# A change to a kernel

A Trainium2 kernel in raw Bass. Each change is traced through the code before it is run; then its result is given, and at the end why.

## The inputs

The reference program's inputs, by name, type and shape:

~~~text
L0_attn_x: float32 [1, 1024, 256]
L0_attn_Wq: float32 [16, 256, 16]
L0_attn_bq: float32 [16, 16]
L0_attn_Wk: float32 [16, 256, 16]
L0_attn_bk: float32 [16, 16]
L0_attn_Wv: float32 [16, 256, 16]
L0_attn_bv: float32 [16, 16]
L0_attn_Wo: float32 [256, 256]
L0_attn_bo: float32 [256]
L0_ffn_router_w: float32 [32, 256]
L0_ffn_router_b: float32 [32]
L0_ffn_gate_w: float32 [32, 192, 256]
L0_ffn_up_w: float32 [32, 192, 256]
L0_ffn_down_w: float32 [32, 256, 192]
L0_ffn_shared_gate_w: float32 [192, 256]
L0_ffn_shared_up_w: float32 [192, 256]
L0_ffn_shared_down_w: float32 [256, 192]
L1_attn_wq: float32 [256, 256]
L1_attn_wk: float32 [256, 256]
L1_attn_wv: float32 [256, 256]
L1_attn_wo: float32 [256, 256]
L1_ffn_w_norm: float32 [256]
L1_ffn_w_router: float32 [256, 32]
L1_ffn_w_gate: float32 [32, 256, 176]
L1_ffn_w_up: float32 [32, 256, 176]
L1_ffn_w_down: float32 [32, 176, 256]
L1_ffn_sw_gate: float32 [256, 704]
L1_ffn_sw_up: float32 [256, 704]
L1_ffn_sw_down: float32 [704, 256]
L1_ffn_w_shared_gate: float32 [256, 1]
~~~

## The kernel

This version passes the check below. Parts that the changes do not touch are left out, as marked.

~~~python
import numpy as np
import concourse.bass as bass
from concourse import mybir
from contextlib import ExitStack
F32 = mybir.dt.float32
BF16 = mybir.dt.bfloat16
I32 = mybir.dt.int32
U32 = mybir.dt.uint32
ALU = mybir.AluOpType
ACT = mybir.ActivationFunctionType
AX = mybir.AxisListType
P = 128
T = 1024
NT = T // P
D = 256
KD = D // P
H = 16
DH = D // H
HG = 4
NG = H // HG
CH = 512
NC = T // CH
TPC = CH // P
E = 32
K = 4
# ... lines 26 to 28 left out
BIG = 1.0e30
# ... lines 30 to 37 left out
NPROD = 7
KQ = NPROD * DH
NSH = 2
KX = KQ + NSH
# ... lines 42 to 44 left out
HALF = P // 2
# ... lines 46 to 49 left out
SHARED_AT = (0, NC * (SFULL[0] + 1))
# ... lines 51 to 68 left out
def uses(g, ring):
    return g // ring + 1
def rows_before(i):
    return min(i, NROWT - 1) + 1
def turn_before(i):
    return min(2 * i + 1, i + LAG)
def copy_before(i):
    return min(2 * i + 1, i + LAG)
GATES_AT = D
W = D + K
RANKS, LISTS = 0, 1
PHASES = ((0, 0), (0, 1), (1, 0), (1, 1), (2, 0), (3, 0), (2, 1), (3, 1))
NPH = len(PHASES)
HEAD_START = 2
def steps_of(c):
    if c == 0:
        return list(range(TPC))
    return [b for x in range(TPC) for b in (x, TPC + x)]
STEPS = [(n, g, c, b) for n, (g, c) in enumerate(PHASES) for b in steps_of(c)]
NSTEP = len(STEPS)
PHASE_AT = [next(st for st, x in enumerate(STEPS) if x[0] == n) for n in range(NPH)] + [NSTEP]
TURN_STEP = 3
def max_units():
    units = []
    for i in range(NT):
        if i >= TPC:
            units += [(0, i, hh, 1, 0, CH) for hh in range(HG)]
        w = (i % TPC + 1) * P
        n = {1: 4, 2: 2, 3: 1, 4: 1}[w // P]
        units += [(1, i, hh, n, (i // TPC) * CH, w) for hh in range(0, HG, n)]
    return units
# ... lines 100 to 105 stand in the diff
PB = 3
OWN_AHEAD = 6
LATE_K = {4: (6, 0), 7: (6, 1), 10: (7, 0), 13: (7, 1)}
DEALT = ((((0, 1),), 0, 4), (((1, 0),), 3, 4), (((1, 1),), 4, 13), (((2, 0), (3, 0), (2, 1)), 13, 29), (((3, 1),), 29, 37))
ROWS_BEHIND = ((0, 1),)
ROWS_AT = {(1, 0): 5, (1, 1): 13, (2, 0): 18, (3, 0): 21, (2, 1): 29, (3, 1): 37}
ROWS_BY_ACT = 2
FRONT_AT = {(6, 4): (("yT", 0, 0), ("yT", 0, 1)), (6, 6): (("proj", 0, 0),), (6, 7): (("proj", 0, 1),),
            (7, 6): (("fT", 0, 0), ("fT", 0, 1)), (7, 7): (("logits", 0, 0),)}
def schedule():
    def maxima(g, c):
        return [("max", g, u) for u in range(CHUNK_UNITS[0] * c, CHUNK_UNITS[c])]
    out = maxima(0, 0) + [("rows", 0, 0)] + maxima(0, 1)[:OWN_AHEAD]
    dealt = [[] for _ in range(NSTEP + HEAD_START)]
    for phases, first, last in DEALT:
        units = [x for g, c in phases for x in maxima(g, c)[OWN_AHEAD if (g, c) == (0, 1) else 0:]]
        for q, x in enumerate(units):
            dealt[first + q * (last - first) // len(units)].append(x)
        if phases[-1] in ROWS_BEHIND:
            dealt[last - 1].append(("rows",) + phases[-1])
    for st in range(NSTEP + HEAD_START):
        n, s = (STEPS[st][0], st - PHASE_AT[STEPS[st][0]]) if st < NSTEP else (NPH, st - NSTEP)
        more = dealt[st] + [("rows", g, c) for (g, c), at in ROWS_AT.items() if at == st]
        if s == TURN_STEP and n >= 1:
            more.append(("turn", n - 1, 0))
        more += FRONT_AT.get((n, s), ())
        for p in range(2):
            if st < NSTEP:
                out.append(("score", st, p))
            out += more[:1]
            more = more[1:]
        if st >= HEAD_START:
            out.append(("weigh", st - HEAD_START))
# ... lines 139 to 143 left out
UNITS = [x for x in SCHEDULE if x[0] not in ("score", "weigh")] + list(REAR)
UNIT_NO = {x: n for n, x in enumerate(UNITS)}
def emptier(x):
    if x[0] == "rows":
        return "maxT"
    return "turn_act" if x in (("yT", 1, 0), ("fT", 1, 0)) else "unit_out"
EMPTIED = [(emptier(x), sum(emptier(z) == emptier(x) for z in UNITS[:n + 1])) for n, x in enumerate(UNITS)]
DIAGONAL = [b >= TPC * c for _, _, c, b in STEPS]
def masked_steps(st):
    return sum(DIAGONAL[:st + 1])
NORMS = (("attention0a", TPC), ("attention0b", TPC), ("experts0b", 2), ("attention1", TPC), ("experts1b", TPC), ("sum1", NT))
NORMED = {name: sum(t for _, t in NORMS[:n]) for n, (name, _) in enumerate(NORMS)}
DVE_NORMS = (("experts0a", TPC), ("experts0b", 2), ("attention1", TPC))
DVE_NORMED = {name: sum(t for _, t in DVE_NORMS[:n]) for n, (name, _) in enumerate(DVE_NORMS)}
# ... lines 158 to 167 left out
UP_ORDER = (tuple(range(NC * (SFULL[0] + 1))), (0, 1, 2, 3, 5, 4) + tuple(range(6, NC * (SFULL[1] + 1))))
# ... lines 169 to 174 left out
class Chain:
    def __init__(self, eng, sem):
        self.eng, self.sem, self.n = eng, sem, 0
    def step(self, ins):
        self.n += 1
        ins.then_inc(self.sem, 1)
    def wait(self, back=0):
# ... lines 182 to 184 left out
    def link(self, ins):
        self.step(ins)
        self.wait()
def build(nc, a, out):
    ctx = ExitStack()
    with ctx:
        sems = {}
        def S(name):
            if name not in sems:
                sems[name] = ctx.enter_context(nc.semaphore(name))
            return sems[name]
        def left(L, m, j, part):
            who, those = ("pool", POOL_PARTS) if (m, j) in POOL_PARTS else ("dve", DVE_PARTS)
            return S(f"left{part}_{who}"), len(those) * L + those.index((m, j)) + 1
        def max_rows(eng, L, g, c):
            for j in range(NSH):
                eng.dma_start(QA[KQ + j:KQ + j + 1, HG * g:HG * (g + 1), c * CH:(c + 1) * CH],
                              mT[HG * j:HG * (j + 1), c * CH:(c + 1) * CH]).then_inc(S(f"max_rows{L}_{c}"), 16)
        def take_part(eng, L, m, j, part):
            eng.wait_ge(S(f"parts_p{part}_{L}"), 2 * m + j + 1)
            q = qkf(m, j)
            eng.tensor_tensor(q if part == 1 else by_rows(part_of(m, j, 2)), q, by_rows(part_of(m, j, part - 1)),
                              ALU.subtract)\
               .then_inc(left(L, m, j, part)[0], 1)
        def sb(name, shape, dt=F32):
# ... lines 210 to 214 left out
        xT = sb("xT", [P, KD, T])
# ... lines 216 to 218 left out
        mask_q = sb("mask_q", [P, P], BF16)
        before = sb("before", [P, P], BF16)
# ... lines 221 to 230 left out
        w_qkv = sb("w_qkv", [P, 3, KD, D])
        w_o = sb("w_o", [P, KD, D])
        bias_qkv = sb("bias_qkv", [P, 3, KD])
        bias_o2 = sb("bias_o2", [1, 2, D])
        cos_t = sb("cos_t", [P, T])
        sin_t = sb("sin_t", [P, T])
        V = sb("V", [P, NT, H, 32])
        w_sgu = sb("w_sgu", [P, KD, 2 * SHARED[1]])
        w_sdn = sb("w_sdn", [P, SFULL[1] + 1, D])
        w_rt = sb("w_rt", [P, KD, E + 1])
        b_rt = sb("b_rt", [P, E])
        w_nm = sb("w_nm", [P, D])
        QA = sb("QA", [P, H, T], BF16)
        KA = sb("KA", [P, H, T], BF16)
        X = sb("X", [P, 10240])
        bias_parts = X[0:3 * 32, 7168:7168 + D].bitcast(BF16)
        bias_left = X[0:1, 7424:7424 + 2 * D]
        bias_mid = X[0:1, 7936:7936 + D].bitcast(BF16)
        def by_rows(t):
            return t.rearrange("p (c n) -> p c n", n=D)
        qk_first = w_sgu[:, :, :].rearrange("p k n -> p (k n)")[:, 0:2 * T].rearrange("p (j c n) -> p j c n", j=2, n=D)
        parts_first = X[:, 7168:10240].bitcast(BF16).rearrange("p (j r t) -> p j r t", j=2, r=PARTS)
        parts_k = sb("parts_k", [P, PARTS, T], BF16)
        parts_q = w_sdn[:, :, :].rearrange("p c n -> p (c n)").bitcast(BF16).rearrange("p (r t) -> p r t", r=PARTS)
        def qkf(m, j):
            return xn[:, TPC * j:TPC * (j + 1), 0:D] if m else qk_first[:, j, :, :]
        def part_of(m, j, part):
            return (parts_first[:, j, part, :], (parts_q, parts_k)[j][:, part, :])[m]
        probs = X[:, 0:PB * 2048].rearrange("p (n h t) -> p n h t", n=PB, h=HG)
        pv_sb = X[:, PB * 2048:PB * 2048 + 1024].rearrange("p (n t) -> p n t", n=2)
        y = hb
        swapped = X[:, 0:2 * T].rearrange("p (a t) -> p a t", a=2)
# ... lines 263 to 268 stand in the diff
        mT = sb("mT", [NSH * HG, T], BF16)
        QAf = QA[:, :, :].rearrange("p h t -> p (h t)").bitcast(F32)
        acts = (hb[:, :, :].rearrange("p t n -> p (t n)"), QAf)
        KAf = KA[:, :, :].rearrange("p h t -> p (h t)").bitcast(F32)
        erows = X[:, 0:OUT_RING * D].rearrange("p (r n) -> p r n", r=OUT_RING)
        rowsT_all = QAf.rearrange("p (k n) -> p k n", k=KD)
        rowsT_ring = X[:, 1024:2048].rearrange("p (r k n) -> p r k n", r=RING, k=KD)
        def rowsT(L, i):
            return rowsT_all[:, :, i * P:(i + 1) * P] if L == 0 else rowsT_ring[:, i % RING, :, :]
        diags = (parts_k[:, :, :].rearrange("p r t -> p (r t)").bitcast(F32), X[:, 3072:3584])
        def gate_diag(x, k):
            n = (K * x + k) * P
            return diags[0][:, n:n + P] if x < PARTS else diags[1][:, k * P:(k + 1) * P]
        eact = X[:, 2048:3072].rearrange("p (r n) -> p r n", r=RING)
        esilu = X[:, 3072:4096].rearrange("p (r n) -> p r n", r=RING)
        ssilu = X[:, 3072:4096].rearrange("p (r n) -> p r n", r=2)
        shout = X[:, 4096:6144].rearrange("p (t n) -> p t n", t=NT)
        Vall = V[:, :, :, :].rearrange("p a b c -> p (a b c)")
        sums = [[t.rearrange("p (t n) -> p t n", t=NT) for t in (Vall[:, 2048:4096], X[:, 8192:10240], Vall[:, 0:2048], last)]
                for last in (hb[:, :, :].rearrange("p t n -> p (t n)"), X[:, 6144:8192])]
        onehot = X[:, 8192:9216].rearrange("p (t k e) -> p t k e", t=NT, k=K)
        prod = X[:, 9216:10240].rearrange("p (t k e) -> p t k e", t=NT, k=K)
        Vf = V[:, :, :, :].rearrange("p a b c -> p (a b c)")
        w_ex = KAf[:, 0:ROW_RING * EW].rearrange("p (r n) -> p r n", r=ROW_RING)
        w_rest = X[:, 6144:6144 + ROW_RING // 2 * D].rearrange("p (r n) -> p r n", r=ROW_RING // 2)
        rows = Vf[:, 0:ROW_RING * D].rearrange("p (r n) -> p r n", r=ROW_RING)
        at_place = Vf[:, 0:2048].bitcast(BF16).rearrange("p (t k n) -> p t k n", t=NT, k=K)
        token_parts = Vf[:, 2048:2048 + NT * K * NROWT].bitcast(BF16).rearrange("p (t k a n) -> p t k a n", t=NT, k=K, a=2)
        in_tile = X[:, 9216:9728].bitcast(BF16).rearrange("p (t k n) -> p t k n", t=NT, k=K)
        empty = sb("empty", [P, D])
        lane = sb("lane", [P, 1])
        minus_half = sb("minus_half", [P, NT])
# ... lines 301 to 355 left out
        ps = ctx.enter_context(nc.psum_tensor("ps", [P, 8, CH], F32))
        block = ctx.enter_context(nc.Block())
        @block.sync
        def _(sp):
            xt = a["x"].rearrange("(t p) d -> p t d", p=P)
            for n in range(NC):
# ... lines 362 to 387 left out
            for L in range(2):
# ... lines 389 to 394 left out
                for x in range(NSH):
                    sp.dma_start(KA[KQ + x:KQ + x + 1, :, :], ones[:, :]).then_inc(S("k_ones"), 16)
                for m in range(KD):
                    for e in range(2):
                        g = 2 * m + e
                        for j, part in COPY_ORDER[m]:
                            dst, those = ((QA, Q_PARTS), (KA, K_PARTS))[j]
                            if part < 2:
                                sp.wait_ge(S(f"parts_p{part + 1}_{L}"), 2 * m + j + 1)
                            else:
                                sp.wait_ge(*left(L, m, j, 2))
                            for r in range(NPROD):
                                if those[r] == part:
                                    sp.dma_start(dst[r:KQ:NPROD, HG * g:HG * (g + 1), :],
                                                 part_of(m, j, part)[GP * e:GP * (e + 1), :])\
                                      .then_inc(S(f"qa_rows{L}_{g}"), 16)
                for n, (g, c) in enumerate(PHASES):
# ... lines 412 to 425 left out
                    if (g, c) == (2, 0):
                        for x in range(2, NG):
                            sp.wait_ge(S(f"qa_rows{L}_{x}"), 16 * 2 * NPROD)
# ... lines 429 to 472 left out
                for i in range(NTILE[L]):
                    if L == 0 and i == W_FIRST:
                        sp.wait_ge(S(f"rows_{W_FIRST - 1}"), 16)
                    if L == 1 and i == ROW_RING:
                        for n in range(NC):
# ... lines 478 to 486 left out
                for k, dst in enumerate(sums[L]):
# ... lines 488 to 491 left out
                    for n in range(NC if k == K - 1 else 1):
                        w = NT // (NC if k == K - 1 else 1)
                        sp.dma_start(dst[:, n * w:(n + 1) * w, :],
                                     outs[L][k * T + n * w * P:k * T + (n + 1) * w * P, :].rearrange("(t p) d -> p t d", p=P))\
                          .then_inc(S(f"sum_in_{k}_{n}"), 16)
# ... lines 497 to 501 left out
        def _(pool):
# ... lines 503 to 509 left out
            for t in (identf, identb, mask_q):
# ... lines 511 to 529 left out
            ch.step(pool.affine_select(out=mask_q[:, :], in_=mask_q[:, :], compare_op=ALU.is_ge, fill=-BIG,
# ... lines 531 to 534 left out
                ch.step(pool.affine_select(out=upto[:, x, :], in_=upto[:, x, :], compare_op=ALU.is_ge, fill=0.0,
                                           base=x - 1, pattern=[[1, E]], channel_multiplier=-1))
            for j in range(QW):
                ch.link(pool.iota(q_no[QR * j:QR * (j + 1), :], pattern=[[0, 1]], base=j, channel_multiplier=QW,
                                  allow_small_or_imprecise_dtypes=True))
            ch.wait()
            pool.memset(empty[:, 0:1], 0.0).then_inc(S("consts"), 1)
            pool.wait_ge(S("consts"), 1)
            def root(name, dst, t0, t1):
                pool.wait_ge(S("root_in"), ROOTS.index(name) + 1)
                pool.tensor_tensor(dst[:, t0:t1], rs_sq[:, t0:t1], minus_half[:, t0:t1], ALU.pow).then_inc(S("root_out"), 1)
                pool.wait_ge(S("root_out"), ROOTS.index(name) + 1)
            for n in range(NC):
                root(f"front{n}", rstd, TPC * n, TPC * (n + 1))
            for L in range(2):
                if L == 1:
                    pool.wait_ge(S("e_down"), NTILE[0])
                if L == 0:
                    ch.link(pool.memset(V[:, :, :, DH + 1:], 0.0))
                    pool.memset(V[:, :, :, DH:DH + 1], 1.0).then_inc(S("v_pad"), 1)
                else:
                    pool.wait_ge(*left(1, 0, 1, 2))
                    for j in range(2):
                        pool.wait_ge(S("qk_sb1"), (2 + j + 1) * NC)
                        ch.step(pool.tensor_tensor(by_rows(cos_late), qkf(1, j), by_rows(cos_t[:, :]), ALU.mult))
                        pool.wait_ge(S("swapped"), j + 1)
                        ch.link(pool.tensor_tensor(by_rows(swapped_late[:, j, :]), by_rows(swapped_late[:, j, :]),
                                                   by_rows(sin_t[:, :]), ALU.mult))
                        pool.tensor_tensor(qkf(1, j), by_rows(cos_late), by_rows(swapped_late[:, j, :]), ALU.add)\
                            .then_inc(S("roped"), 1)
                        pool.wait_ge(S("roped"), 2 + j + 1)
# ... lines 566 to 571 stand in the diff
                    if not DIAGONAL[st]:
                        continue
                    if st in (2, 3):
                        take_part(pool, L, 1, st - 2, 2)
                    off = b * P - c * CH
                    block_p = probs[:, st % PB, :, off:off + P]
                    pool.wait_ge(S(f"exp{L}"), 2 * st + 2)
                    pool.affine_select(out=block_p, in_=block_p, compare_op=ALU.is_ge, fill=0.0, base=0,
                                       pattern=[[0, HG], [1, P]], channel_multiplier=-1).then_inc(S(f"masked{L}"), 1)
                pool.wait_ge(S(f"unit{L}"), UNIT_NO["proj", 1, 1] + 1)
                root(f"tail{L}", rstd, TPC, NT)
                root(f"tail{L}_again", rstd, TPC, NT)
                if L == 1:
                    root("tail1_rms", msq, TPC, NT)
                f = SFULL[L]
                if L == 0:
                    pool.memset(ones_f, 1.0).then_inc(S("zero_rest"), 1)
                    pool.wait_ge(S("zero_rest"), 1)
                pool.memset(acts[L][HALF:P, f * T:(f + 1) * T], 0.0).then_inc(S("zero_rest"), 1)
                pool.memset(w_sdn[HALF:P, f, :], 0.0).then_inc(S("zero_rest"), 1)
                for x in range(2):
                    no = HALF * (1 - x)
                    pool.memset(eact[no:no + HALF, x::2, P:2 * P], 0.0).then_inc(S("zero_rest"), 1)
                def rows_in(i):
                    g = NROWT * L + i
                    if i >= ROW_RING:
                        pool.wait_ge(S("e_tr"), g - ROW_RING + 1)
                    pool.indirect_dma_start(
                        out=rows[:, g % ROW_RING, :], out_offset=None, in_=token_rows[L],
                        in_offset=bass.IndirectOffsetOnAxis(ap=row_of_slot[L][:, i:i + 1], axis=0),
                        bounds_check=T - 1, oob_is_err=False).then_inc(S(f"rows_{g % ROW_RING}"), 16)
# ... lines 603 to 610 left out
                if L == 0:
                    pool.wait_ge(S("span"), 1)
                    ch.link(pool.tensor_copy(seg_n, count_i))
                    ch.link(pool.tensor_scalar(seg_n, seg_n, 1.0, has, ALU.add, ALU.mult))
                    pool.tensor_scalar(upto_n[:, :], upto[:, :, :].rearrange("p a e -> p (a e)"), seg_n, None, ALU.mult)\
                        .then_inc(S("upto"), 1)
                    ch.step(pool.tensor_scalar(span[:, 1:2], span[:, 1:2], 1.0, None, ALU.add))
                    ch.link(pool.tensor_copy(first_q, span_i[:, 0:1]))
                    pool.wait_ge(S("seg_range"), 1)
                    ch.link(pool.tensor_scalar(q_less, seg_range[:, 0:1], float(-QW), first_q, ALU.mult, ALU.add))
# ... lines 621 to 628 left out
                pool.wait_ge(S("rows_out"), 16 * NC * (L + 1))
# ... lines 630 to 643 left out
        def _(pe):
# ... lines 645 to 647 left out
            def transposes(src, ready):
                for n in range(NC):
# ... lines 650 to 655 left out
            for L in range(2):
# ... lines 657 to 660 left out
                def qk_product(u, k):
# ... lines 662 to 664 left out
                    elif k == 0:
                        pe.wait_ge(S(f"v_sb{L}"), 2 * (u - 4) + 2)
                    mm = pe.matmul(ps[:, 4 + u % 4, :], w_qkv[:, j, k, m * P:(m + 1) * P],
                                   xT[:, k, n * CH:(n + 1) * CH], start=(k == 0), stop=(k == KD - 1))
                    if k == KD - 1:
                        mm.then_inc(S(f"qk_ps{L}"), 1)
                def qk_unit(u):
                    for k in range(KD):
                        qk_product(u, k)
                for u in range(4):
                    qk_unit(u)
                for i in range(NT):
                    pe.wait_ge(S(f"qk_sb{L}"), i // 2 + 1)
                    dst = ps[:, 4 + i // 2, i % 2 * D:(i % 2 + 1) * D]
                    for k in range(KD):
                        mm = pe.matmul(dst, xT[:, k, i * P:(i + 1) * P], w_qkv[:, 2, k, :],
                                       start=(k == 0), stop=(k == KD - 1))
                    mm.then_inc(S(f"v_ps{L}"), 1)
                for u in range(4, 8 if L == 1 else 6):
                    qk_unit(u)
                def bank_of(x):
                    return UNIT_NO[x] % RB
                def out_of(x):
                    by, n = EMPTIED[UNIT_NO[x]]
                    return S(f"{by}{L}"), n
                def unit(x):
                    n = UNIT_NO[x]
                    bank = bank_of(x)
                    if n >= RB:
                        pe.wait_ge(*out_of(UNITS[n - RB]))
                    if x[0] == "max":
                        _, g, u = x
                        _, i, h0, nh, s0, w = MAX_UNITS[u]
                        for j in range(nh):
# ... lines 699 to 706 stand in the diff
                        _, g, c = x
                        pe.wait_ge(S(f"neg_max{L}"), PHASES.index((g, c)) + 1)
                        for i in range(TPC):
                            mm = pe.matmul(ps[0:NSH * HG, bank, i * P:(i + 1) * P],
                                           nb[:, TPC * c + i, :, :].rearrange("p a h -> p (a h)"), identb[:, :],
                                           start=True, stop=True)
                    elif x[0] == "turn":
                        pe.wait_ge(S(f"pv_sb{L}"), x[1] + 1)
                        for i in range(TPC):
                            mm = pe.transpose(ps[:, bank, i * P:(i + 1) * P], pv_sb[:, x[1] % 2, i * P:(i + 1) * P],
                                              identf[:, :])
                    elif x[0] == "yT":
                        _, c, k = x
                        pe.wait_ge(*out_of(("turn", PHASES.index((NG - 1, c)), 0)))
                        for i in range(TPC):
                            mm = pe.transpose(ps[:, bank, i * P:(i + 1) * P], y[:, TPC * c + i, k * P:(k + 1) * P], identf[:, :])
                    elif x[0] == "proj":
                        _, c, j = x
                        pe.wait_ge(*out_of(("yT", c, 0)))
                        pe.wait_ge(*out_of(("yT", c, 1)))
                        pe.wait_ge(S("w_o"), 16 * (L + 1))
                        if L == 0:
                            pe.wait_ge(S("bias_parts"), 2)
                            pe.matmul(ps[:, bank, :], ones[0:3 * 32, :], bias_parts, start=True, stop=False)
                        for z in range(2):
                            i = TPC * c + 2 * j + z
                            for k in range(KD):
                                mm = pe.matmul(ps[:, bank, z * D:(z + 1) * D], xT[:, k, i * P:(i + 1) * P], w_o[:, k, :],
                                               start=(k == 0 and L == 1),
                                               stop=(k == KD - 1 and (L == 1 or z == 1)))
                    elif x[0] == "fT":
                        _, c, k = x
# ... lines 739 to 747 left out
                    else:
                        _, c, _ = x
# ... lines 750 to 752 left out
                        for i in range(TPC):
                            for k in range(KD):
                                mm = pe.matmul(ps[:, bank, i * NR[L]:(i + 1) * NR[L]],
                                               xT[:, k, (TPC * c + i) * P:(TPC * c + i + 1) * P], w_rt[:, k, 0:NR[L]],
                                               start=(k == 0), stop=(k == KD - 1))
                    mm.then_inc(S(f"unit{L}"), 1)
                def scores(st, p):
                    _, g, c, b = STEPS[st]
                    off = max(0, b * P - c * CH)
                    if b == 0 and p == 0:
                        pe.wait_ge(S(f"max_rows{L}_{c}"), 16 * NSH * (g + 1))
                    if st >= 1:
                        pe.wait_ge(S(f"exp{L}"), 2 * st + p - 1)
                    for x in range(2):
                        h = HG * g + 2 * p + x
                        mm = pe.matmul(ps[:, 4 + 2 * p + x, off:CH], KA[0:KX, h, b * P:(b + 1) * P],
                                       QA[0:KX, h, c * CH + off:(c + 1) * CH], start=True, stop=True)
                    mm.then_inc(S(f"sc{L}"), 1)
                def weigh(st):
                    n, g, c, b = STEPS[st]
                    off = max(0, b * P - c * CH)
                    pe.wait_ge(S(f"exp{L}"), 2 * st + 2)
                    if DIAGONAL[st]:
                        pe.wait_ge(S(f"masked{L}"), masked_steps(st))
                    if b == 0 and n >= 1:
                        pe.wait_ge(S(f"pv_sb{L}"), n)
                    for x in range(HG):
                        mm = pe.matmul(ps[32 * x:32 * x + 32, RB, off:CH], V[:, b, HG * g + x, :],
                                       probs[:, st % PB, x, off:CH], start=(b == 0), stop=(b == TPC * (c + 1) - 1))
                    mm.then_inc(S(f"pv{L}"), 1)
                for x in SCHEDULE:
                    if x[0] == "max" and x[2] == 0:
                        pe.wait_ge(S(f"qa_rows{L}_{x[1]}"), 16 * 2 * NPROD)
                    if x == ("score", 0, 0):
                        pe.wait_ge(S(f"v_sb{L}"), NT)
                        pe.wait_ge(S("v_pad"), 1 + 2 * L)
                        pe.wait_ge(S(f"qk_sb{L}"), 2 * KD * NC)
# ... lines 790 to 799 left out
                def shared_up(u, those=(0, 1), ks=range(KD)):
# ... lines 801 to 805 left out
                    for x in those:
                        col = (x * SFULL[L] + j if j < SFULL[L] else 2 * SFULL[L]) * P
                        for k in ks:
                            mm = pe.matmul(ps[:, up_bank(L, u, x), :], w_sgu[:, k, col:col + P],
                                           xT[:, k, n * CH:(n + 1) * CH], start=(k == 0), stop=(k == KD - 1))
# ... lines 811 to 836 left out
                pe.wait_ge(S(f"picked{L}"), NC)
# ... lines 838 to 890 left out
                else:
# ... lines 892 to 896 left out
                    for i in range(TPC):
                        if i < 2:
                            pe.wait_ge(S("s_act1"), nsc * NC - 2 + 2 * i)
# ... lines 900 to 949 left out
                pe.wait_ge(S(f"s_act{L}"), nsc * NC)
# ... lines 951 to 978 left out
                for k in range(K):
                    pe.wait_ge(S("gate_diag"), K * len(ON_PE[0]) * L + len(ON_PE[L]) * (k + 1))
                    for x, i in enumerate(ON_PE[L]):
                        if x == 0 or k == K - 1:
                            pe.wait_ge(S(f"sum_in_{k}_{i // TPC if k == K - 1 else 0}"), 16 * (L + 1))
# ... lines 984 to 988 left out
        def _(act):
            for L in range(2):
                def xT_copy():
                    for k in range(KD):
                        act.wait_ge(S("turned"), NC * turned(f"a{L}") + k + 1)
                        nc.scalar.activation(xT[:, k, 0:CH], ps[:, k, :], ACT.Copy).then_inc(S("xT_act"), 1)
                def turn_copy(x):
                    n = UNIT_NO[x]
                    act.wait_ge(S(f"unit{L}"), n + 1)
                    if L == 0 and x[0] == "yT":
                        ins = nc.scalar.activation(xT[:, 0, CH:T], ps[:, n % RB, :], ACT.Identity, bias=bias_qkv[:, 2, 0:1])
                    else:
                        ins = nc.scalar.activation(xT[:, 0, CH:T], ps[:, n % RB, :], ACT.Copy)
                    ins.then_inc(S(f"turn_act{L}"), 1)
# ... lines 1003 to 1013 left out
                for n in range(NC if L == 0 else 1):
# ... lines 1015 to 1020 left out
                def qk_out(u):
# ... lines 1022 to 1025 left out
                    if L == 0:
                        ins = nc.scalar.activation(dst, src, ACT.Identity, bias=bias_qkv[:, j, m:m + 1])
                    else:
                        ins = nc.scalar.activation(dst, src, ACT.Copy)
                    ins.then_inc(S(f"qk_sb{L}"), 1)
                def split(m, j, part):
                    n = 2 * m + j
                    if part == 0 and L == 0:
                        act.wait_ge(S(f"qk_sb{L}"), (n + 1) * NC)
                    if part == 0 and L == 1:
                        act.wait_ge(S("roped"), n + 1)
                    if part == 1:
                        act.wait_ge(*left(L, m, j, 1))
                    nc.scalar.activation(by_rows(part_of(m, j, part)), qkf(m, j), ACT.Copy)\
                      .then_inc(S(f"parts_p{part + 1}_{L}"), 1)
                def v_out(q):
                    act.wait_ge(S(f"v_ps{L}"), 2 * q + 2)
                    for i in (2 * q, 2 * q + 1):
                        nc.scalar.activation(V[:, i, :, 0:DH],
                                             ps[:, 4 + q, i % 2 * D:(i % 2 + 1) * D].rearrange("p (h d) -> p h d", h=H),
                                             ACT.Copy).then_inc(S(f"v_sb{L}"), 1)
# ... lines 1047 to 1075 left out
                def exps(st, p):
                    _, _, c, b = STEPS[st]
                    off = max(0, b * P - c * CH)
                    act.wait_ge(S(f"sc{L}"), 2 * st + p + 1)
                    if p == 0 and st >= PB:
                        act.wait_ge(S(f"pv{L}"), st - PB + 1)
                    nc.scalar.activation(probs[:, st % PB, 2 * p:2 * p + 2, off:CH], ps[:, 4 + 2 * p:6 + 2 * p, off:CH],
                                         ACT.Exp, scale=SCALE).then_inc(S(f"exp{L}"), 1)
                def pv_copy(n):
# ... lines 1085 to 1087 left out
                    nc.scalar.activation(pv_sb[:, n % 2, :], ps[:, RB, :], ACT.Copy).then_inc(S(f"pv_sb{L}"), 1)
                for x in SCHEDULE:
# ... lines 1090 to 1095 left out
                    elif x[0] == "rows":
                        _, g, c = x
                        act.wait_ge(S(f"unit{L}"), UNIT_NO[x] + 1)
                        if g >= 1:
                            act.wait_ge(S(f"max_rows{L}_{c}"), 16 * NSH * g)
                        nc.scalar.activation(mT[:, c * CH:(c + 1) * CH], ps[0:NSH * HG, UNIT_NO[x] % RB, :],
# ... lines 1102 to 1117 left out
                def shared_silu(u):
# ... lines 1119 to 1122 left out
                    if u % nsc < SFULL[L]:
                        ins = nc.scalar.activation(ssilu[:, q % 2, :], ps[:, up_bank(L, u, 0), :], ACT.Silu)
                    else:
                        ins = nc.scalar.activation(ssilu[HALF:HALF + srest, q % 2, :], ps[0:srest, up_bank(L, u, 0), :],
                                                   ACT.Silu)
                    ins.then_inc(S("s_silu"), 1)
                def token_hi():
                    if L == 0:
                        act.wait_ge(S("in_tile"), 1)
                    else:
                        act.wait_ge(S("picked1"), NC)
                    for i in range(NT):
                        for k in range(K):
                            ins = nc.scalar.activation(parts[:, i, k, 0, :], (in_tile if L == 0 else onehot)[:, i, k, :],
                                                       ACT.Copy, scale=float(i * P + (k - K) * T))
                        ins.then_inc(S("token_hi"), 1)
# ... lines 1139 to 1151 left out
                else:
# ... lines 1153 to 1158 left out
                    act.wait_ge(S("unit_out1"), EMPTIED[UNIT_NO["logits", 1, 0]][1])
# ... lines 1160 to 1207 left out
        def _(dve):
            ch = Chain(dve, S("dve_own"))
            v = nc.vector
            def inv_sqrt(dst, src, eps, t0, t1):
                y, half, sq, big = (t[:, t0:t1] for t in (dst, rs_half, rs_sq, rs_big))
                ch.step(v.tensor_scalar(sq, src, eps, None, ALU.add))
                ch.link(v.tensor_scalar(half, src, eps, -0.5, ALU.add, ALU.mult))
                ch.link(v.tensor_scalar(y.bitcast(I32), sq.bitcast(I32), -0.5, float(0x5F3759DF), ALU.mult, ALU.add))
# ... lines 1216 to 1218 left out
                ch.link(v.scalar_tensor_tensor(sq, sq, 5.0 / 3.0, sq, ALU.add, ALU.mult))
                ch.link(v.scalar_tensor_tensor(y, sq, 1.25, big, ALU.add, ALU.mult))
                ch.link(v.tensor_tensor(sq, y, y, ALU.mult))
                ch.link(v.tensor_tensor(sq, sq, half, ALU.mult))
                ch.link(v.scalar_tensor_tensor(y, sq, 1.5, y, ALU.add, ALU.mult))
            def root_here(name, src, eps, t0, t1):
                v.tensor_scalar(rs_sq[:, t0:t1], src, eps, None, ALU.add).then_inc(S("root_in"), 1)
# ... lines 1226 to 1237 left out
            def owe(first, t0, t1):
                if first:
                    ch.step(v.scalar_tensor_tensor(owed[:, t0:t1], mv[:, t0:t1, 0], -1.0, rstd[:, t0:t1], ALU.mult, ALU.mult))
                else:
                    ch.link(shift_of(t0, t1))
                    ch.step(v.tensor_tensor(owed[:, t0:t1], owed[:, t0:t1], shift[:, t0:t1], ALU.add))
            def add_scaled(tiles, src, stats_in):
                added = []
                for i in tiles:
                    ch.step(v.scalar_tensor_tensor(xres[:, i, :], src(i), rstd[:, i:i + 1], xres[:, i, :], ALU.mult, ALU.add))
# ... lines 1248 to 1255 left out
            def xT_copy():
                for k in range(KD):
                    dve.wait_ge(S("turned"), NC * turned(f"a{L}") + KD + k + 1)
                    v.tensor_copy(xT[:, k, CH:T], ps[:, KD + k, :]).then_inc(S("xT_dve"), 1)
            halves = (list(range(0, TPC)), list(range(TPC, NT)))
            for L in range(2):
                for n in range(NC if L == 0 else 0):
# ... lines 1263 to 1271 left out
                xT_copy()
                def turn_pairs(j, m):
                    swap = [x ^ HG for x in range(32)]
                    return v.stream_shuffle(by_rows((swapped_late if m else swapped)[:, j, :]), qkf(m, j), swap)
                if L == 1:
                    dve.wait_ge(S("rope"), 32)
                    for j in range(2):
                        q, by_sin = qkf(0, j), by_rows(swapped[:, j, :])
                        dve.wait_ge(S("qk_sb1"), (j + 1) * NC)
                        ch.link(turn_pairs(j, 0))
                        if j == 1:
                            take_part(dve, 1, 0, 0, 1)
                        ch.step(v.tensor_tensor(by_sin, by_sin, by_rows(sin_t[:, :]), ALU.mult))
                        ch.link(v.tensor_tensor(by_rows(by_cos[:, j, :]), q, by_rows(cos_t[:, :]), ALU.mult))
                        v.tensor_tensor(q, by_rows(by_cos[:, j, :]), by_sin, ALU.add).then_inc(S("roped"), 1)
                if L == 0:
                    take_part(dve, 0, 0, 0, 1)
                take_part(dve, L, 0, 0, 2)
                take_part(dve, L, 0, 1, 1)
                take_part(dve, L, 0, 1, 2)
                def turn_later(j):
                    dve.wait_ge(S("qk_sb1"), (2 + j + 1) * NC)
                    turn_pairs(j, 1).then_inc(S("swapped"), 1)
                if L == 1:
                    turn_later(0)
                def in_bank(i):
                    return ps[:, UNIT_NO["proj", i // TPC, i % TPC // 2] % RB, i % 2 * D:(i % 2 + 1) * D]
                def take_unit(x):
                    n = UNIT_NO[x]
                    dve.wait_ge(S(f"unit{L}"), n + 1)
                    if x[0] == "max":
                        _, g, u = x
# ... lines 1304 to 1312 stand in the diff
                            dve.wait_ge(S(f"unit_out{L}"), EMPTIED[n][1])
                            if c == 1:
                                ch.link(v.tensor_tensor(mx[:, 1, its, :], mx[:, 1, its, :], mx[:, 0, its, :], ALU.max))
                            ch.link(v.tensor_scalar(nb[:, its, 0, :], mx[:, 1, its, :], -1.0, None, ALU.mult))
                            v.scalar_tensor_tensor(nb[:, its, 1, :], mx[:, 1, its, :], -1.0, nb[:, its, 0, :],
                                                   ALU.mult, ALU.subtract).then_inc(S(f"neg_max{L}"), 1)
                            if L == 1 and (g, c) == (0, 0):
                                turn_later(1)
                    elif x[0] == "turn":
                        g, c = PHASES[x[1]]
                        t = ps[:, n % RB, :].rearrange("p (i h d) -> p i h d", i=TPC, h=HG)
                        ch.link(v.reciprocal(rden[:, x[1] % 2, :, :], t[:, :, :, DH]))
                        v.tensor_tensor(
                            y[:, TPC * c:TPC * (c + 1), HG * DH * g:HG * DH * (g + 1)].rearrange(
                                "p i (h d) -> p i h d", h=HG),
                            t[:, :, :, 0:DH],
                            rden[:, x[1] % 2, :, :].rearrange("p i (h o) -> p i h o", o=1).broadcast_to([P, TPC, HG, DH]),
                            ALU.mult).then_inc(S(f"unit_out{L}"), 1)
                    elif x[0] in ("yT", "fT"):
                        _, c, k = x
                        dst = xT[:, k, CH * c:CH * (c + 1)]
                        if L == 0 and x[0] == "yT":
                            dve.wait_ge(S("bias_qkv"), 16)
                            ins = v.tensor_scalar(dst, ps[:, n % RB, :], bias_qkv[:, 2, k:k + 1], None, ALU.add)
                        else:
                            ins = v.tensor_copy(dst, ps[:, n % RB, :])
                        ins.then_inc(S(f"unit_out{L}"), 1)
                    elif x[0] == "proj":
                        _, c, j = x
                        for i in range(TPC * c + 2 * j, TPC * c + 2 * j + 2):
                            ch.step(v.bn_stats(stats[:, i, :], in_bank(i)))
                    else:
                        c = x[1]
                        t0, t1 = TPC * c, TPC * (c + 1)
                        lps = ps[:, n % RB, 0:TPC * NR[L]].rearrange("p (t e) -> p t e", t=TPC)
                        if L == 0:
                            v.tensor_tensor(lg[:, t0:t1, 0:E], lps,
                                            b_rt[:, :].rearrange("p (o e) -> p o e", o=1).broadcast_to([P, TPC, E]), ALU.add)\
# ... lines 1351 to 1353 left out
                def add_output(c):
                    t0, t1 = TPC * c, TPC * (c + 1)
                    scales(t0, t1, f"tail{L}" if c == 1 else None)
                    def stats_in(i):
                        ins = v.bn_stats(stats[:, i, :], xres[:, i, :])
                        if i % 2 == 1:
                            ins.then_inc(S(f"unit_out{L}"), 1)
                        else:
                            ch.step(ins)
                    add_scaled(range(t0, t1), in_bank, stats_in)
                    owe(L == 0, t0, t1)
                    dve.wait_ge(S(f"unit_out{L}"), EMPTIED[UNIT_NO["proj", c, 1]][1])
# ... lines 1366 to 1375 left out
                def pick(c):
# ... lines 1377 to 1395 left out
                    with nc.allow_low_precision(reason="zeros and ones"):
                        v.tensor_reduce(picked[:, t0:t1, :], onehot[:, t0:t1].rearrange("p t k e -> p t e k"), AX.X,
                                        ALU.add).then_inc(S(f"picked{L}"), 1)
                def out_of(x):
                    by, n = EMPTIED[UNIT_NO[x]]
# ... lines 1401 to 1431 left out
                def shared_mult(u):
# ... lines 1433 to 1435 left out
                    if j < SFULL[L]:
                        ins = v.tensor_tensor(actv[:, j, n * CH:(n + 1) * CH], ps[:, up_bank(L, u, 1), :],
                                              ssilu[:, q % 2, :], ALU.mult)
                    else:
                        up = slice(HALF, HALF + srest)
                        ins = v.tensor_tensor(actv[0:srest, j, n * CH:(n + 1) * CH], ps[up, up_bank(L, u, 0), :],
                                              ssilu[up, q % 2, :], ALU.mult)
                    ins.then_inc(S(f"s_act{L}"), 1)
# ... lines 1444 to 1471 left out
                def top_less():
                    if L == 1:
# ... lines 1474 to 1476 left out
                        ch.link(v.tensor_reduce(gate[:, :, :], prod[:, :, :, :], AX.X, ALU.add))
                    ins = v.tensor_tensor(gate[:, :, :], top[:, :, 0:K] if L == 0 else gate[:, :, :], top[:, :, 0:1].broadcast_to([P, NT, K]), ALU.subtract)
                    ins.then_inc(S(f"less_top{L}"), 1)
# ... lines 1480 to 1482 left out
                def gates():
                    dve.wait_ge(S(f"gate_exp{L}"), 1 + L)
                    ch.link(v.tensor_reduce(gsum[:, :], gate[:, :, :] if L == 0 else gall[:, :, :], AX.X, ALU.add))
# ... lines 1486 to 1497 left out
                else:
                    shared_mult(4)
                    dve.wait_ge(S("sgate"), 1)
                    ch.step(v.tensor_scalar(sgate[:, :], sgate[:, :], 1.0, 0.5, ALU.add, ALU.mult))
                dve.wait_ge(S(f"ranks{L}"), 1)
                rank = ps[:, RANKS, 0:NT * E].rearrange("p (t e) -> p t e", t=NT)
                if L == 0:
# ... lines 1505 to 1507 left out
                    ch.link(v.scalar_tensor_tensor(span[:, 1:2], span[:, 0:1], -1.0, cnt[:, :], ALU.add, ALU.add))
# ... lines 1509 to 1512 left out
                    ins = v.tensor_tensor(dest[:, :, :], rank,
                                          tbeg[:, :].rearrange("p (o e) -> p o e", o=1).broadcast_to([P, NT, E]), ALU.add)
                else:
                    ch.step(v.tensor_scalar(dest[:, :, :], rank, CAP - 0.5, SKIP, ALU.is_gt, ALU.mult))
                    ch.link(v.tensor_scalar(tbeg[:, :], iota_e[:, :], -float(CAP), None, ALU.mult))
                    ch.link(v.tensor_tensor(dest[:, :, :], dest[:, :, :], rank, ALU.add))
                    ins = v.tensor_tensor(dest[:, :, :], dest[:, :, :],
                                          tbeg[:, :].rearrange("p (o e) -> p o e", o=1).broadcast_to([P, NT, E]), ALU.add)
                ins.then_inc(S("dest_done"), 1)
# ... lines 1522 to 1525 left out
                ch.link(v.tensor_reduce(slot[:, :, :], prod[:, :, :, :], AX.X, ALU.add))
# ... lines 1527 to 1531 left out
                def at_places(q):
                    for i in range(QT * q, QT * (q + 1)):
                        for k in range(K):
                            ins = v.tensor_scalar(at_place[:, i, k, :], iota_p[:, :], place[:, i, k:k + 1], None, ALU.is_equal)
                    ins.then_inc(S("at_place"), 1)
                def tokens():
# ... lines 1538 to 1541 left out
                    v.tensor_tensor(less, ps[:, LISTS, 2 * P:2 * P + n], fill, ALU.add).then_inc(S("less"), 1)
                    dve.wait_ge(S("less"), L + 1)
                    if L == 0:
                        ch.link(v.tensor_scalar(token_row, less, float(K * T), None, ALU.add))
                        v.tensor_scalar(row_of_slot[0][:, :], token_row, T - 1, None, ALU.bitwise_and).then_inc(S("tokens"), 1)
                    else:
                        ch.link(v.scalar_tensor_tensor(fill, less, 0.0, spare_row[:, 0:n], ALU.is_equal, ALU.mult))
                        v.scalar_tensor_tensor(token[L][:, 0:n], less, float(K * T), fill, ALU.add, ALU.add)\
# ... lines 1550 to 1553 left out
                        v.tensor_tensor(row_of_slot[L][:, :], token_row, fill, ALU.add).then_inc(S("tokens"), 1)
                def segments():
# ... lines 1556 to 1558 left out
                    ch.link(v.scalar_tensor_tensor(row_at, iota_t[:, :], float(QW), seg[:, 2, :], ALU.mult, ALU.add))
                    ch.link(v.tensor_scalar(window_q, row_at, float((NROWT - 1) * QW), None, ALU.min))
                    v.tensor_scalar(seg_at, window_q[0:1, :], float(QR), None, ALU.mult).then_inc(S("segments"), 1)
                def used_segments():
                    ch.link(v.tensor_scalar(used, seg[0:1, 1, :], 0.0, 16.0, ALU.is_gt, ALU.mult))
                    ch.link(v.tensor_reduce(used_f, used.rearrange("o (m x) -> o x m", x=OUT_RING), AX.X, ALU.add))
                    v.tensor_copy(used_rows, used_f).then_inc(S("segments"), 1)
                def places():
# ... lines 1567 to 1573 left out
                    ch.link(v.tensor_scalar(seg_row, window_q, float(QR), lane[:, 0:1], ALU.mult, ALU.add))
# ... lines 1575 to 1581 left out
                    v.scalar_tensor_tensor(token[0][:, :], seg_row, float(K * T), filler, ALU.add, ALU.add)\
# ... lines 1583 to 1603 left out
                else:
                    ch.link(v.scalar_tensor_tensor(place, minus_up[:, :, 0:K], float(CAP), slot[:, :, :],
                                                   ALU.mult, ALU.add))
# ... lines 1607 to 1615 left out
                    def gated(tiles):
                        for i in tiles:
                            dve.wait_ge(S("sh_down"), NT + i + 1)
                            v.scalar_tensor_tensor(shout[:, i, :], ps[:, shared_bank(L, i), 0:D], sgate[:, i:i + 1], hb[:, i, :],
                                                   ALU.mult, ALU.add).then_inc(S("sh_sb"), 1)
# ... lines 1621 to 1649 left out
                def add_plane(k, tiles):
                    dve.wait_ge(S(f"sum_in_{k}_{tiles[0] // TPC if k == K - 1 else 0}"), 16 * (L + 1))
                    for i in tiles:
                        if i in added:
                            ch.until(added[i])
                        ins = v.scalar_tensor_tensor(shout[:, i, :], sums[L][k][:, i, :],
                                                     xn[:, i, GATES_AT + k:GATES_AT + k + 1], shout[:, i, :],
                                                     ALU.mult, ALU.add)
                        if L == 0 and (k, i) == (K - 2, on_dve[-1]):
                            ins.then_inc(S("summed0"), 1)
                        else:
                            ch.step(ins)
# ... lines 1662 to 1680 left out
                for tiles in halves:
                    add_plane(K - 1, [i for i in tiles if i in on_dve])
                    for i in tiles:
                        if i in on_dve:
                            ch.until(added[i])
                        else:
                            x = ON_PE[L].index(i)
                            dve.wait_ge(S("planes_ps"), len(ON_PE[0]) * L + x + 1)
                            if L == 1:
                                ch.link(v.tensor_tensor(shout[:, i, :], shout[:, i, :], ps[:, 2 + x, 0:D], ALU.add))
# ... lines 1691 to 1700 left out
                else:
                    ch.link(shift_of(0, NT))
                    v.tensor_tensor(shift[:, :], shift[:, :], owed[:, :], ALU.add).then_inc(S("scaled"), 1)
                    for i in range(NT):
                        dve.wait_ge(S("normed"), NORMED["sum1"] + i + 1)
                        v.tensor_tensor(xres[:, i, :], xres[:, i, :], shout[:, i, :], ALU.add).then_inc(S("final"), 1)
# ... lines 1707 to 1760 left out
~~~

## The check

Each version is built for the chip and then run in the instruction-level simulator with its race detector on. The run must end, and the outputs must be finite and agree with the reference within bounds. A version can fail by a data race, a semaphore race, a deadlock, NaN or inf, wrong values, a read of memory that it has not written, or a refusal by the build. The simulator fills memory that was never written with NaN and refuses most reads of bytes that still belong to an earlier tile.

## Change 1, to the kernel above

~~~diff
--- before.py
+++ after.py
@@ -100,6 +100,9 @@
 MAX_UNITS = max_units()
 NMAX = len(MAX_UNITS)
 CHUNK_UNITS = [sum(u[1] < TPC * (c + 1) for u in MAX_UNITS) for c in range(NC)]
+def masked_by_dve(g, u):
+    _, i, _, nh, s0, w = MAX_UNITS[u]
+    return g > 0 and nh == 1 and s0 + w == (i + 1) * P
 def part_chunk(u):
     return int(u >= CHUNK_UNITS[0])
 RB = 3
@@ -263,6 +266,8 @@
         by_cos = X[:, 2 * T:4 * T].rearrange("p (a t) -> p a t", a=2)
         swapped_late = hb[:, :, :].rearrange("p (j c) n -> p j (c n)", j=2)
         cos_late = X[:, PB * 2048:PB * 2048 + T]
+        mask_wide = xT[:, 1, CH:T]
+        mask_sums = xT[:, 0, CH:T].bitcast(BF16).rearrange("p (r n) -> p r n", r=2)
         rden = sb("rden", [P, 2, TPC, HG])
         mx = sb("mx", [P, 2, NT, HG])
         nb = sb("nb", [P, NT, NSH, HG], BF16)
@@ -566,6 +571,11 @@
                 for j in range(2):
                     take_part(pool, L, 1, j, 1)
                 for st, (_, _, c, b) in enumerate(STEPS):
+                    if st == 0:
+                        pool.wait_ge(S(f"qk_sb{L}"), 2 * KD * NC)
+                        pool.wait_ge(S(f"v_sb{L}"), NT)
+                        ch.step(pool.memset(mask_wide[:, 0:CH - P], 0.0))
+                        pool.tensor_copy(mask_wide[:, CH - P:CH], mask_q[:, :]).then_inc(S("mask_wide"), 1)
                     if L == 0 and st == PHASE_AT[4]:
                         pool.wait_ge(S("qa_rows0_3"), 16 * 2 * NPROD)
                         pool.memset(bias_parts, 0.0).then_inc(S("bias_parts"), 1)
@@ -699,8 +709,8 @@
                             h = HG * g + h0 + j
                             diag = s0 + w == (i + 1) * P
                             mm = pe.matmul(ps[:, bank, j * w:(j + 1) * w], QA[0:KQ, h, i * P:(i + 1) * P],
-                                           KA[0:KQ, h, s0:s0 + w], start=True, stop=not diag)
-                            if diag:
+                                           KA[0:KQ, h, s0:s0 + w], start=True, stop=not diag or masked_by_dve(g, u))
+                            if diag and not masked_by_dve(g, u):
                                 mm = pe.matmul(ps[:, bank, (j + 1) * w - P:(j + 1) * w], identb[:, :], mask_q[:, :],
                                                start=False, stop=True)
                     elif x[0] == "rows":
@@ -1304,9 +1314,15 @@
                         part, i, h0, nh, _, w = MAX_UNITS[u]
                         if g > 0 and u in (0, CHUNK_UNITS[0]):
                             dve.wait_ge(S(f"neg_max{L}"), PHASES.index((g - 1, part_chunk(u))) + 1)
-                        v.tensor_reduce(mx[:, part, i, h0:h0 + nh],
-                                        ps[:, n % RB, 0:nh * w].rearrange("p (h w) -> p h w", h=nh), AX.X, ALU.max)\
-                         .then_inc(S(f"unit_out{L}"), 1)
+                        if masked_by_dve(g, u):
+                            dve.wait_ge(S("mask_wide"), L + 1)
+                            dve.wait_ge(S(f"unit_out{L}"), EMPTIED[n][1] - 2)
+                            ins = v.tensor_tensor_reduce(mask_sums[:, u % 2, 0:w], ps[:, n % RB, 0:w], mask_wide[:, CH - w:CH], 1.0,
+                                                         -BIG, ALU.add, ALU.max, mx[:, part, i, h0:h0 + 1])
+                        else:
+                            ins = v.tensor_reduce(mx[:, part, i, h0:h0 + nh],
+                                                  ps[:, n % RB, 0:nh * w].rearrange("p (h w) -> p h w", h=nh), AX.X, ALU.max)
+                        ins.then_inc(S(f"unit_out{L}"), 1)
                         if u + 1 in CHUNK_UNITS:
                             c = CHUNK_UNITS.index(u + 1)
                             its = slice(TPC * c, TPC * (c + 1))
~~~

### Trace

1. Hunks in order.
- Hunk 1: adds `masked_by_dve(g, u)`, true for g > 0, nh == 1 and a diagonal unit.
- Hunk 2: adds `mask_wide = xT[:, 1, CH:T]` (fp32, 512 columns) and `mask_sums`, a bf16 view [P, 2, 512] of `xT[:, 0, CH:T]`.
- Hunk 3 (pool, st == 0): waits on `qk_sb{L}` ≥ 8 and `v_sb{L}` ≥ 8, a memset of `mask_wide[:, 0:384]` on the chain semaphore, a copy of `mask_q` into `mask_wide[:, 384:512]` that increments the new semaphore `mask_wide`.
- Hunk 4 (PE): for such units the score matmul gets `stop=True` and the mask matmul is dropped.
- Hunk 5 (DVE): for such units waits on `mask_wide` ≥ L+1 and `unit_out{L}` ≥ own count − 2, then `tensor_tensor_reduce` from `ps` and `mask_wide` into `mask_sums[:, u % 2]` and `mx`.

2. Which units are affected. Diagonal units per tile i: w = 128 (1 unit), 256 (2 units), 384 (4 units, nh = 1), 512 (4 units, nh = 1). Chunk 0: i=0 is u=0, i=1 u=1..2, i=2 u=3..6, i=3 u=7..10, so CHUNK_UNITS[0] = 11. Chunk 1: i=4 u=11..15, i=5 u=16..21, i=6 part 0 u=22..25 and diagonal 26..29, i=7 part 0 u=30..33 and diagonal 34..37. Part-0 units have s0 + w = 512 = (i+1)·128 only for i = 3, and exist only for i ≥ 4, so none is selected. Selected: u = 3..10, 26..29, 34..37 for g = 1..3.

3. Values. For w = 384, `mask_wide[:, 128:512]` is 256 zeros then the 128 mask columns; for w = 512, 384 zeros then the mask. The mask lands on the last 128 columns, the columns `(j + 1) * w - P:(j + 1) * w` of the removed matmul with j = 0. The row maximum starting from −BIG equals the old one. Masked sums near −1e30 are finite in bf16. `mask_sums[:, r, 0:w]` has 512 bf16 per row r, and w ≤ 512 fits.

4. Legality. One tensor input is in PSUM, one in SBUF, both fp32. The Trainium skill, "PSUM — Partial Sum Buffer", allows a VectorE instruction one PSUM tensor input, which is the case here. The output is bf16 in SBUF; the accumulator goes to `mx`, declared with the default F32, so the accumulation is not low precision. Pool operands `mask_wide` and `mask_q` are both SBUF. The definition of `tensor_tensor_reduce` is not printed, so the argument order cannot be tested; the Trainium skill does not say.

5. PE. The changed unit is now one matmul with `start=True, stop=True`; `mm.then_inc(S(f"unit{L}"), 1)` attaches to it. No wait goes with the removed matmul. DVE's `dve.wait_ge(S(f"unit{L}"), n + 1)` still precedes the PSUM read, and the bank is still released by one `unit_out` increment per unit, so `EMPTIED` counts hold.

6. Does the pool overwrite `xT[:, 1, 512:1024]` while the projections still read it? Readers are `qk_product` and the V matmuls. `qk_sb{L}` reaches 2·KD·NC = 8 after ACT has emptied all eight qk units, each following `qk_ps`; `v_sb{L}` reaches 8 after `act.wait_ge(S(f"v_ps{L}"), 2 * q + 2)` for q = 3. The DVE `xT_copy` writes of those bytes precede those matmuls. For L = 0 the loop `range(4, 8 if L == 1 else 6)` defers units 6 and 7; their place is in left-out lines (790 to 799). The pool's `take_part(pool, L, 1, j, 1)` for j = 1, directly above, already waits `parts_p1_L` ≥ 4, which follows `split(1, 1, 0)` with `act.wait_ge(qk_sb, (n + 1) * NC)` = 8 for L = 0. For L = 1 the pool has already waited `qk_sb1` ≥ (2+1+1)·2 = 8. The new `qk_sb` wait is therefore met on arrival. `v_sb` ≥ 8 depends on PE and ACT work that PE itself awaits at ("score", 0, 0); `v_pad` for L = 0 is issued by the pool earlier. No cycle forms.

7. Is the memset ordered before the DVE read? The memset increments only the chain semaphore through `ch.step`; no `ch.wait()` stands before the `tensor_copy`. DVE waits on `mask_wide`, which only the copy increments. The two pool writes touch disjoint columns (0..383 and 384..511), so they do not conflict with each other. The question is whether completion of the copy implies completion of the memset. The Trainium skill, "GPSIMD Engine Reference", states that each Q7 core serves its own 16 partitions, begins the next instruction once it has finished its share of the current one, and that an instruction completes when all eight cores have their writes landed. Both instructions cover partitions 0..127 with the same core per partition, so the copy's completion on all cores comes after each core's share of the memset. A further route is `masked{L}`: PE waits on it in `weigh(0)`, ahead of the `unit{L}` increment that DVE waits on for u = 3 of g = 1. The order rests on per-core sequence, not on an increment of the memset itself; this is the thinnest point.

8. Read of `mask_q` by the pool: written in the preamble by `affine_select` under `ch.step`, followed by `ch.wait()` and the `consts` wait. Closed.

9. Deadlock on `mask_wide`? DVE first waits at ("max", 1, 3), dealt at steps 3..4. The pool needs `parts_p1`, `qk_sb` and `v_sb` by then. For L = 1 it also needs `swapped` ≥ 2, from `turn_later(1)`, issued by DVE at (g, c) == (0, 0), before any g = 1 unit. Counts: one increment per layer, waits 1 and 2. The second increment follows `qk_sb1`, which follows all DVE work of layer 0's attention.

10. Write after write on `mask_sums`. u = 3 writes row 1, u = 4 row 0, u = 5 row 1. With own count m, the wait for m − 2 covers the unit two back, the last possible writer of the same row within a phase. Across phases: u = 10 (row 0) then next phase u = 3 (row 1), u = 4 (row 0), with units 0..2 between. In the dealt order (2,0), (3,0), (2,1) the phases are consecutive. From u = 29 to u = 34 four units lie between. All same-row pairs are at least two counts apart. The `mx` writes sit behind the unchanged `neg_max` wait and are read after `dve.wait_ge(unit_out, EMPTIED[n][1])`.

11. Later writers of the borrowed bytes. ("yT", 1, 0) is emptied by ACT into `xT[:, 0, CH:T]`, ("yT", 1, 1) by DVE into `xT[:, 1, CH:T]`. PE issues them after `out_of(("turn", PHASES.index((3, 1)), 0))`, a `unit_out` count above every max unit, since (3,1) maxima end by step 37. The front units ("yT", 0, k) and ("fT", 0, k) write `xT[:, k, 0:512]`, and ("proj", 0, j) reads tiles 0..3 only; none touches columns 512..1023. No SBUF is added.

12. Weighing. Values, counts, bank release and reuse of `xT` close on quoted waits. The riskiest new access is the DVE read of `mask_wide[:, 0:384]`, closed by `dve.wait_ge(S("mask_wide"), L + 1)` together with the per-core order of step 7; should the detector not credit that order, a data race would be first. Second is the builder's acceptance of the new instruction. A pass is forecast.

Verdict before the run: it passes the check (chance of passing: 66 in 100).

### Result

The version passed the check. It also gave the right result on a Trainium2 chip.

## Why change 1 passed

A near version failed with a data race:

~~~text
RaceCondition: Single-core race (core 0)
WRITE(xT) without proper synchronization with prior op WRITE(xT) which is DVE instruction #73, but this WRITE is only synchronized with DVE instructions through #71.
Prior Instruction I-9816 : DVE TENSOR_TENSOR_REDUCE_ADD_MAX wait:S[mask_wide]>=1 out=[dt.float32@xT_set+512:[[2048, 128], [1, 384]], dt.float32@mx_set+40:[[64, 128], [1, 1]]] in=[dt.float32@ps_set+512:[[4096, 128], [1, 384]], dt.float32@xT_set+1664:[[2048, 128], [1, 384]], -1000000000000000000000000000000, 1] isa_opcode=174 verify=True op_name=TENSOR_TENSOR_REDUCE_ADD_MAX rd1_en=True subdim=0 shape=CustomDveShape.TTSS imm2=0.0 row=1 perf_max=0 stateful=False 
[cut]
~~~

From that version to this one:

~~~diff
--- before.py
+++ after.py
@@ -267,5 +267,6 @@
         swapped_late = hb[:, :, :].rearrange("p (j c) n -> p j (c n)", j=2)
         cos_late = X[:, PB * 2048:PB * 2048 + T]
-        mask_wide, mask_sum = xT[:, 1, CH:T], xT[:, 0, CH:T]
+        mask_wide = xT[:, 1, CH:T]
+        mask_sums = xT[:, 0, CH:T].bitcast(BF16).rearrange("p (r n) -> p r n", r=2)
         rden = sb("rden", [P, 2, TPC, HG])
         mx = sb("mx", [P, 2, NT, HG])
@@ -1316,5 +1317,6 @@
                         if masked_by_dve(g, u):
                             dve.wait_ge(S("mask_wide"), L + 1)
-                            ins = v.tensor_tensor_reduce(mask_sum[:, 0:w], ps[:, n % RB, 0:w], mask_wide[:, CH - w:CH], 1.0,
+                            dve.wait_ge(S(f"unit_out{L}"), EMPTIED[n][1] - 2)
+                            ins = v.tensor_tensor_reduce(mask_sums[:, u % 2, 0:w], ps[:, n % RB, 0:w], mask_wide[:, CH - w:CH], 1.0,
                                                          -BIG, ALU.add, ALU.max, mx[:, part, i, h0:h0 + 1])
                         else:
~~~

The weak place is the elementwise output of the new `tensor_tensor_reduce`. It is scratch that no printed line reads, but each masked unit writes it.

In the near version every such unit wrote `mask_sum[:, 0:w]`, the same bytes of `xT[:, 0, CH:T]`. The message shows a prior TENSOR_TENSOR_REDUCE_ADD_MAX writing 384 floats at `xT_set+512`, DVE instruction #73, while the later write is synchronized only through #71. Its accumulator output `mx_set+40` is part 1, tile 2, `h0` = 0, so it is u = 3. The text is cut before the later write, but the counts fit the next masked unit of the same tile, u = 4: with `RB = 3`, `pe.wait_ge(*out_of(UNITS[n - RB]))` orders a unit only after the one three back, which is #71 when u = 4 is #74. Its waits were on `unit{L}` and `mask_wide`, and neither counts completion of the earlier DVE write.

The rule comes from the message: two writes to the same bytes on DVE need a semaphore order or an explicit drain between them, and queue order is not credited. The Trainium skill, "VectorE: DVE Perf Modes", measures the same-engine hazard for a read after a write and says nothing of two writes. The near version on a chip: not run.

This version closes it with two edits. The bf16 view splits the same 512 floats into two rows of 512, and `mask_sums[:, u % 2, 0:w]` gives neighbouring units disjoint bytes. `dve.wait_ge(S(f"unit_out{L}"), EMPTIED[n][1] - 2)` waits until the unit two counts back has completed. Two writes to one row have at least one max unit between them, so that wait covers the earlier one.

The trace in hindsight. The forecast was right. Step 10 decided it: alternate rows plus the wait on `EMPTIED[n][1] - 2`. One detail there is false: "u = 10 (row 0) then next phase u = 3" holds only from (2, 0) to (3, 0); after u = 10 of (1, 0) or (3, 0) the next masked unit is u = 26, also row 0, with units 11..25 between, still covered. Step 9 is loose in two places without changing its result: `DEALT` puts all eleven units of (1, 0) at step 3, not steps 3..4, and for L = 1 the pool also waits on `e_down`, `left(1, 0, 1, 2)` and `roped`. Step 12 ranked the memset read as riskiest; the near run points at `mask_sums`. The pass settles that the detector accepted step 7's order and that the builder accepts step 4's instruction, whose argument order was unprinted. Step 6 rested on left-out lines for qk units 6 and 7.

To carry over. When a fused VectorE reduce gains a scratch output in raw Bass, list every instruction that writes those bytes and check that each repeat write stands behind a wait that covers the previous writer (directly or through another engine) or, for a writer on the same engine, an explicit drain, even on the same engine and even if nothing reads the scratch.
